# A change to a kernel

A Trainium2 kernel in Tile for eight cores. Each change is traced through the code before it is run; then its result is given, and at the end why.

## The inputs

From the reference program:

~~~python
kernel_name = 'mk_adaln_d1_jaxref_r4_254cea'
~~~

The reference program's inputs, by name, type and shape, before any split over the cores:

~~~text
L0_attn_x: bfloat16 [4, 2048, 256]
L0_attn_qkv_w: bfloat16 [256, 768]
L0_attn_qkv_b: bfloat16 [768]
L0_attn_out_w: bfloat16 [256, 256]
L0_attn_out_b: bfloat16 [256]
L0_ffn_gate_w: bfloat16 [16, 256]
L0_ffn_gate_bias: bfloat16 [16]
L0_ffn_w1: bfloat16 [16, 192, 256]
L0_ffn_w2: bfloat16 [16, 256, 192]
L0_ffn_w3: bfloat16 [16, 192, 256]
L0_ffn_ws1: bfloat16 [192, 256]
L0_ffn_ws2: bfloat16 [256, 192]
L0_ffn_ws3: bfloat16 [192, 256]
L0_c: bfloat16 [4, 256]
L0_wmod: bfloat16 [256, 1536]
~~~

## The kernel

This version passes the check below.

~~~python
import numpy as np
import ml_dtypes
from concourse import mybir
import concourse.bass as bass
BF = mybir.dt.bfloat16
F32 = mybir.dt.float32
I32 = mybir.dt.int32
ACT = mybir.ActivationFunctionType
OP = mybir.AluOpType
AX = mybir.AxisListType
B, T, D = 4, 2048, 256
H, HD = 16, 16
E, I = 16, 192
NCH = 4
MT = 26
FREE = 256
def input_shard_spec():
    ab = ("core_a", "core_b")
    return {"L0_attn_x": (ab, None, None), "L0_c": (ab, None)}
def _tables():
    bf = ml_dtypes.bfloat16
    inv = 1.0 / 10000.0 ** (np.arange(0, HD, 2, dtype=np.float32) / HD)
    fr = np.arange(T, dtype=np.float32)[:, None] * inv[None, :].astype(np.float32)
    rope = np.concatenate([np.sin(fr), np.cos(fr)], -1).astype(np.float32)
    S = rope[:, 0::2].T
    C = rope[:, 1::2].T
    C16 = np.concatenate([C, C], 0)
    S16 = np.concatenate([S, S], 0)
    tab = np.zeros((2, 128, 2, T), np.float32)
    mask = np.zeros((2, 128, 64), np.float32)
    for par in range(2):
        perm = np.concatenate(
            [np.concatenate([t * 128 + par * 64 + np.arange(64), t * 128 + (1 - par) * 64 + np.arange(64)]) for t in range(16)]
        )
        tab[par, :, 0] = np.tile(C16[:, perm], (8, 1))
        tab[par, :, 1] = np.tile(S16[:, perm], (8, 1))
        p = np.arange(64)
        mask[par, :64] = (p[:, None] <= p[None, :]).astype(np.float32)
        mask[par, 64:] = float(par)
    p = np.arange(128)
    cols = np.stack(
        [(p // 16) % 2 == 0, (p // 16) % 2 == 1, p % 32 == 16, p % 32 == 0], 1
    ).astype(np.float32)
    misc = np.zeros((128, 136), np.float32)
    misc[:, :128] = np.eye(128)
    misc[:, 128:136] = (p[:, None] // 16) == np.arange(8)[None, :]
    return tab.astype(bf), mask.astype(bf), cols, misc.astype(bf), np.eye(128, dtype=np.float32)
def kernel(tc, ins, outs):
    nc = tc.nc
    out = outs[0]
    x = ins["L0_attn_x"]
    tab, mask, cols, misc, ident32 = _tables()
    tab_d = nc.inline_tensor(tab, name="ropetab")
    mask_d = nc.inline_tensor(mask, name="masktab")
    cols_d = nc.inline_tensor(cols, name="colstab")
    misc_d = nc.inline_tensor(misc, name="misctab")
    id32_d = nc.inline_tensor(ident32, name="ident32tab")
    idx16 = np.zeros((128, 2, 16), np.int32)
    idx16[:] = 15 - np.arange(16)[None, None, :]
    idx4 = np.zeros((128, 8), np.int32)
    idx4[:] = 3 - (np.arange(8) % 4)[None, :]
    idx_d = nc.inline_tensor(np.concatenate([idx16.reshape(128, 32), idx4], 1), name="idxtab")
    comb_d = [nc.dram_tensor(f"comb_dram{c}", [E, 256], BF) for c in range(NCH)]
    from contextlib import ExitStack
    with ExitStack() as st:
        const = st.enter_context(tc.sbuf_pool(name="const", bufs=1))
        wk = st.enter_context(tc.sbuf_pool(name="wk", bufs=2))
        pp = st.enter_context(tc.sbuf_pool(name="pp", bufs=4))
        rp = st.enter_context(tc.sbuf_pool(name="rp", bufs=8))
        ps_s = st.enter_context(tc.psum_pool(name="ps_s", bufs=2))
        ps_a = st.enter_context(tc.psum_pool(name="ps_a", bufs=1))
        ps_y = st.enter_context(tc.psum_pool(name="ps_y", bufs=1))
        ps_g = st.enter_context(tc.psum_pool(name="ps_g", bufs=2))
        def gu(shape, dt, name):
            return ps_g.tile(shape, dt, name=name, tag="gu")
        pid = nc.sync.partition_id()
        par = nc.sync.snap(pid % 2)
        opar = nc.sync.snap(1 - par)
        def raw(shape, name):
            return rp.tile(shape, BF, name=name, tag="raw")
        xt = [raw([128, 4, D], f"xt{c}") for c in range(NCH)]
        xv = x[:, :, :].rearrange("b (t two i) d -> (b two) i t d", two=2, i=64)
        c_col = const.tile([128, 2], BF, name="c_col")
        nc.scalar.dma_start(out=c_col[:], in_=ins["L0_c"][0, :].rearrange("(k p) -> p k", p=128))
        wqkv = [raw([128, 768], f"wqkv{k}") for k in range(2)]
        wmod = const.tile([128, 2, 1536], BF, name="wmod")
        nc.sync.dma_start(out=xt[0][0:64], in_=xv[bass.ds(par, 1), :, 0:4, :])
        nc.sync.dma_start(out=xt[0][64:128], in_=xv[bass.ds(opar, 1), :, 0:4, :])
        nc.scalar.dma_start(out=wmod[:], in_=ins["L0_wmod"][:, :].rearrange("(k p) n -> p k n", p=128))
        for k in range(2):
            nc.scalar.dma_start(out=wqkv[k][:], in_=ins["L0_attn_qkv_w"][128 * k : 128 * k + 128, :])
        miscs = const.tile([128, 136], BF, name="miscs")
        nc.gpsimd.dma_start(out=miscs[:], in_=misc_d[:, :])
        identb = miscs[:, 0:128]
        colc = const.tile([128, 4], F32, name="colc")
        nc.gpsimd.dma_start(out=colc[:], in_=cols_d[:, :])
        brow = const.tile([1, 768], BF, name="brow")
        nc.gpsimd.dma_start(out=brow[:], in_=ins["L0_attn_qkv_b"][:].rearrange("(o n) -> o n", o=1))
        rtab = const.tile([128, 2, T], BF, name="rtab")
        tv = tab_d[:, :, :, :]
        nc.sync.dma_start(out=rtab[:, :, 0:512], in_=tv[bass.ds(par, 1), :, :, 0:512])
        for c in range(1, NCH):
            nc.sync.dma_start(out=xt[c][0:64], in_=xv[bass.ds(par, 1), :, 4 * c : 4 * c + 4, :])
            nc.sync.dma_start(out=xt[c][64:128], in_=xv[bass.ds(opar, 1), :, 4 * c : 4 * c + 4, :])
        maskt = const.tile([128, 64], BF, name="maskt")
        nc.sync.dma_start(out=maskt[:], in_=mask_d[:, :, :][bass.ds(par, 1), :, :])
        nc.sync.dma_start(out=rtab[:, :, 512:], in_=tv[bass.ds(par, 1), :, :, 512:])
        xo = const.tile([128, 8, D], BF, name="xo")
        xo_v = x[:, :, :].rearrange("b (cq tt two i) d -> (b two) tt i cq d", two=2, i=64, tt=2)
        for tt in range(2):
            nc.sync.dma_start(out=xo[64 * tt : 64 * tt + 64], in_=xo_v[bass.ds(par, 1), tt, :, :, :])
        wo_raw = const.tile([128, 2, D], BF, name="wo_raw")
        nc.gpsimd.dma_start(out=wo_raw[:], in_=ins["L0_attn_out_w"][:, :].rearrange("(k p) n -> p k n", p=128))
        obrow = const.tile([1, D], BF, name="obrow")
        nc.gpsimd.dma_start(out=obrow[:], in_=ins["L0_attn_out_b"][:].rearrange("(o n) -> o n", o=1))
        gw_raw = const.tile([16, D], BF, name="gw_raw")
        nc.gpsimd.dma_start(out=gw_raw[:], in_=ins["L0_ffn_gate_w"][:, :])
        gb16 = const.tile([128, E], BF, name="gb16")
        nc.gpsimd.dma_start(out=gb16[:], in_=ins["L0_ffn_gate_bias"][:].rearrange("(o n) -> o n", o=1).broadcast_to([128, E]))
        id32 = const.tile([128, 128], F32, name="id32")
        nc.gpsimd.dma_start(out=id32[:], in_=id32_d[:, :])
        idxt = const.tile([128, 40], I32, name="idxt")
        nc.gpsimd.dma_start(out=idxt[:], in_=idx_d[:, :])
        KE = const.tile([128, 2, T], BF, name="KE")
        KO = const.tile([128, 2, T], BF, name="KO")
        QE = const.tile([128, 2, 1024], BF, name="QE")
        QO = const.tile([128, 2, 1024], BF, name="QO")
        V = const.tile([128, 16, H, 17], BF, name="V")
        w1T = const.tile([128, 2, MT * 128], BF, name="w1T")
        w3T = const.tile([128, 2, MT * 128], BF, name="w3T")
        w2T = const.tile([128, MT, D], BF, name="w2T")
        nc.gpsimd.memset(V[:, :, :, 16:17], 1.0)
        ones1 = const.tile([1, 128], BF, name="ones1")
        nc.vector.memset(ones1[:], 1.0)
        mhalf = const.tile([128, 16], F32, name="mhalf")
        nc.gpsimd.memset(mhalf[:], -0.5)
        ctan = const.tile([128, 2], F32, name="ctan")
        nc.scalar.activation(ctan[:], c_col[:], ACT.Tanh, scale=0.5)
        csil = const.tile([128, 2], BF, name="csil")
        chalf = const.tile([128, 2], F32, name="chalf")
        nc.vector.tensor_scalar(out=chalf[:], in0=c_col[:], scalar1=0.5, scalar2=None, op0=OP.mult)
        nc.vector.scalar_tensor_tensor(out=csil[:], in0=ctan[:], scalar=1.0, in1=chalf[:], op0=OP.add, op1=OP.mult)
        csb = const.tile([128, 2, 128], BF, name="csb")
        nc.vector.tensor_copy(out=csb[:], in_=csil[:].unsqueeze(2).broadcast_to([128, 2, 128]))
        mps = gu([128, 12], F32, "mps")
        for j in range(12):
            for k in range(2):
                nc.tensor.matmul(mps[:, j : j + 1], lhsT=wmod[:, k, 128 * j : 128 * j + 128], rhs=csil[:, k : k + 1], start=(k == 0), stop=(k == 1))
        modc = const.tile([128, 12], F32, name="modc")
        nc.vector.tensor_copy(out=modc[:], in_=mps[:])
        opc = const.tile([128, 12], F32, name="opc")
        nc.vector.tensor_scalar(out=opc[:], in0=modc[:], scalar1=1.0, scalar2=None, op0=OP.add)
        sab = const.tile([128, 2], BF, name="sab")
        nc.vector.tensor_copy(out=sab[:], in_=modc[:, 0:2])
        Wp = [raw([128, 4, 256], f"Wp{k}") for k in range(2)]
        bp = const.tile([1, 4, 256], BF, name="bp")
        engs = [nc.vector, nc.scalar]
        def perm(dst, src, eng_i):
            s = src.rearrange("p (h j two) -> p h two j", h=H, two=2)
            da = dst[:, 0, :].rearrange("p (h two j) -> p h two j", h=H, two=2)
            db = dst[:, 1, :].rearrange("p (h two j) -> p h two j", h=H, two=2)
            if eng_i == 0:
                nc.vector.tensor_copy(out=da, in_=s)
                nc.vector.tensor_scalar(out=db[:, :, 0, :], in0=s[:, :, 1, :], scalar1=-1.0, scalar2=None, op0=OP.mult)
                nc.vector.tensor_copy(out=db[:, :, 1, :], in_=s[:, :, 0, :])
            else:
                nc.scalar.copy(da, s)
                nc.scalar.mul(db[:, :, 0, :], s[:, :, 1, :], -1.0)
                nc.scalar.copy(db[:, :, 1, :], s[:, :, 0, :])
        for k in range(2):
            for qk in range(2):
                perm(Wp[k][:, 2 * qk : 2 * qk + 2, :], wqkv[k][:, 256 * qk : 256 * qk + 256], k)
        for qk in range(2):
            perm(bp[:, 2 * qk : 2 * qk + 2, :], brow[:, 256 * qk : 256 * qk + 256], qk)
        bps = gu([128, 10], F32, "bps")
        for j in range(10):
            for k in range(2):
                lw = Wp[k][:, j // 2, 128 * (j % 2) : 128 * (j % 2) + 128] if j < 8 else wqkv[k][:, 512 + 128 * (j - 8) : 640 + 128 * (j - 8)]
                nc.tensor.matmul(bps[:, j : j + 1], lhsT=lw, rhs=sab[:, k : k + 1], start=(k == 0), stop=False)
            lb = bp[:, j // 2, 128 * (j % 2) : 128 * (j % 2) + 128] if j < 8 else brow[:, 512 + 128 * (j - 8) : 640 + 128 * (j - 8)]
            nc.tensor.matmul(bps[:, j : j + 1], lhsT=lb, rhs=ones1[:, 0:1], start=False, stop=True)
        bcol = const.tile([128, 10], F32, name="bcol")
        nc.vector.tensor_copy(out=bcol[:], in_=bps[:])
        bvb = const.tile([128, 2], BF, name="bvb")
        nc.vector.tensor_copy(out=bvb[:], in_=bcol[:, 8:10])
        Ws = const.tile([128, 2, 4, 256], BF, name="Ws")
        Wv = const.tile([128, 2, 256], BF, name="Wv")
        for k in range(2):
            nc.vector.tensor_scalar(out=Ws[:, k], in0=Wp[k][:], scalar1=opc[:, 2 + k : 3 + k], scalar2=None, op0=OP.mult)
            nc.vector.tensor_scalar(out=Wv[:, k], in0=wqkv[k][:, 512:768], scalar1=opc[:, 2 + k : 3 + k], scalar2=None, op0=OP.mult)
        eps5 = 1e-5
        def proj(c):
            xn = wk.tile([128, 4, D], BF, name="xn")
            mv = wk.tile([128, 4, 2], F32, name="mv")
            for t in range(4):
                s6 = wk.tile([128, 6], F32, name="s6")
                nc.vector.bn_stats(out=s6[:], in_=xt[c][:, t, :])
                nc.vector.bn_aggr(out=mv[:, t, :], in_=s6[:])
            ve = wk.tile([128, 4], F32, name="ve")
            nc.vector.tensor_scalar(out=ve[:], in0=mv[:, :, 1], scalar1=eps5, scalar2=None, op0=OP.add)
            rs = wk.tile([128, 4], F32, name="rs")
            nc.gpsimd.tensor_tensor(out=rs[:], in0=ve[:], in1=mhalf[:, 0:4], op=OP.pow)
            yield
            for t in range(4):
                nc.vector.tensor_scalar(out=xn[:, t, :], in0=xt[c][:, t, :], scalar1=mv[:, t, 0:1], scalar2=rs[:, t : t + 1], op0=OP.subtract, op1=OP.mult)
            yield
            tp = gu([128, 2, 4, 128], BF, "tp")
            for t in range(4):
                for k in range(2):
                    nc.tensor.transpose(tp[:, k, t, :], xn[:, t, 128 * k : 128 * k + 128], identb)
            cs = slice(512 * c, 512 * c + 512)
            xnT = wk.tile([128, 2, 4, 128], BF, name="xnT")
            nc.vector.tensor_copy(out=xnT[:], in_=tp[:])
            yield
            own = xnT
            rto = rtab[:, :, cs].rearrange("p s (t f) -> p s t f", t=4)
            for g in range(2):
                q1 = gu([128, 2, 4, 64], F32, "q1")
                for ab in range(2):
                    for k in range(2):
                        nc.tensor.matmul(q1[:, ab], lhsT=Ws[:, k, ab, 128 * g : 128 * g + 128], rhs=own[:, k, :, 0:64], start=(k == 0), stop=(k == 1))
                ta = wk.tile([128, 2, 256], BF, name="ta_q")
                for ab in range(2):
                    nc.vector.scalar_tensor_tensor(
                        out=ta[:, ab].rearrange("p (t f) -> p t f", t=4), in0=q1[:, ab], scalar=bcol[:, 2 * ab + g : 2 * ab + g + 1],
                        in1=rto[:, ab, :, 0:64], op0=OP.add, op1=OP.mult)
                qs = wk.tile([128, 256], BF, name="qs")
                nc.vector.tensor_tensor(out=qs[:], in0=ta[:, 0], in1=ta[:, 1], op=OP.add)
                nc.vector.tensor_scalar(out=QE[:, g, 256 * c : 256 * c + 256], in0=qs[:], scalar1=colc[:, 0:1], scalar2=None, op0=OP.mult)
                nc.vector.tensor_scalar(out=QO[:, g, 256 * c : 256 * c + 256], in0=qs[:], scalar1=colc[:, 1:2], scalar2=None, op0=OP.mult)
                yield
                ta = wk.tile([128, 2, 512], BF, name="ta_k")
                for ab in range(2):
                    k1 = gu([128, 512], F32, "k1")
                    for k in range(2):
                        nc.tensor.matmul(k1[:], lhsT=Ws[:, k, 2 + ab, 128 * g : 128 * g + 128], rhs=xnT[:, k].rearrange("p t f -> p (t f)"), start=(k == 0), stop=(k == 1))
                    nc.vector.scalar_tensor_tensor(
                        out=ta[:, ab], in0=k1[:], scalar=bcol[:, 4 + 2 * ab + g : 5 + 2 * ab + g], in1=rtab[:, ab, cs], op0=OP.add, op1=OP.mult)
                    yield
                ks = wk.tile([128, 512], BF, name="ks")
                nc.vector.tensor_tensor(out=ks[:], in0=ta[:, 0], in1=ta[:, 1], op=OP.add)
                nc.vector.tensor_scalar(out=KE[:, g, cs], in0=ks[:], scalar1=colc[:, 0:1], scalar2=colc[:, 2:3], op0=OP.mult, op1=OP.add)
                nc.vector.tensor_scalar(out=KO[:, g, cs], in0=ks[:], scalar1=colc[:, 1:2], scalar2=colc[:, 3:4], op0=OP.mult, op1=OP.add)
                yield
            for t2 in range(2):
                vp = gu([128, 2, 256], F32, "vp")
                for t in range(2):
                    tt = 4 * c + 2 * t2 + t
                    for k in range(2):
                        nc.tensor.matmul(vp[:, t], lhsT=xnT[:, k, 2 * t2 + t, :], rhs=Wv[:, k, :], start=(k == 0), stop=(k == 1))
                    nc.vector.tensor_copy(out=V[:, tt, :, 0:16], in_=vp[:, t].rearrange("p (h d) -> p h d", h=H))
                yield
        gab = const.tile([128, 2, D], F32, name="gab")
        Wo = const.tile([128, 2, D], BF, name="Wo")
        obg = const.tile([1, D], BF, name="obg")
        gwT = const.tile([128, 2, E], F32, name="gwT")
        def wprep_small():
            gp = gu([128, 2, D], F32, "gp")
            for j, off in ((0, 512), (1, 1280)):
                for k in range(2):
                    nc.tensor.matmul(gp[:, j], lhsT=csb[:, k, :], rhs=wmod[:, k, off : off + 256], start=(k == 0), stop=(k == 1))
            sg = wk.tile([128, 2, D], F32, name="sg", tag="yg")
            ag = wk.tile([128, 2, D], F32, name="ag", tag="yg")
            nc.vector.tensor_scalar(out=sg[:], in0=gp[:], scalar1=0.0, scalar2=2.0, op0=OP.is_ge, op1=OP.mult)
            nc.vector.tensor_scalar(out=sg[:], in0=sg[:], scalar1=-1.0, scalar2=None, op0=OP.add)
            nc.vector.tensor_tensor(out=ag[:], in0=sg[:], in1=gp[:], op=OP.mult)
            nc.vector.scalar_tensor_tensor(out=gab[:], in0=ag[:], scalar=0.25, in1=sg[:], op0=OP.max, op1=OP.mult)
            nc.vector.tensor_tensor(out=Wo[:], in0=wo_raw[:], in1=gab[:, 0:1, :].broadcast_to([128, 2, D]), op=OP.mult)
            yield
            op = gu([1, D], F32, "op")
            for k in range(2):
                nc.tensor.matmul(op[:], lhsT=bvb[:, k : k + 1], rhs=wo_raw[:, k, :], start=(k == 0), stop=False)
            nc.tensor.matmul(op[:], lhsT=ones1[:, 0:1], rhs=obrow[:], start=False, stop=True)
            nc.vector.tensor_tensor(out=obg[:], in0=op[:], in1=gab[0:1, 0, :], op=OP.mult)
            gt = gu([128, 2, E], BF, "gt")
            for k in range(2):
                nc.tensor.transpose(gt[:, k, :], gw_raw[:, 128 * k : 128 * k + 128], miscs[0:16, 0:16])
            nc.vector.tensor_copy(out=gwT[:], in_=gt[:])
            yield
        groups = [(0, 6), (6, 6), (12, 6), (18, 6), (24, 2)]
        def load_rows(w, ws, m0, n, name):
            r = raw([128, 6, D], name)
            if m0 < 24:
                nc.gpsimd.dma_start(out=r[:], in_=ins[w][:, :, :].flatten_outer_dims()[128 * m0 : 128 * (m0 + n), :].rearrange("(m p) h -> p m h", p=128))
            else:
                nc.gpsimd.memset(r[64:128, 1, :], 0.0)
                nc.gpsimd.dma_start(out=r[:, 0, :], in_=ins[ws][0:128, :])
                nc.gpsimd.dma_start(out=r[0:64, 1, :], in_=ins[ws][128:192, :])
            return r
        def load_cols(m0, n, name):
            r = raw([128, 2, 768], name)
            if m0 < 24:
                e0 = m0 * 128 // I
                for k in range(2):
                    nc.gpsimd.dma_start(
                        out=r[:, k, :].rearrange("p (e i) -> p e i", i=I),
                        in_=ins["L0_ffn_w2"][e0 : e0 + 4, 128 * k : 128 * k + 128, :].rearrange("e p i -> p e i"))
            else:
                nc.gpsimd.memset(r[:, :, I:256], 0.0)
                for k in range(2):
                    nc.gpsimd.dma_start(out=r[:, k, 0:I], in_=ins["L0_ffn_ws2"][128 * k : 128 * k + 128, :])
            return r
        def wprep():
            for m0, n in groups:
                r1 = load_rows("L0_ffn_w1", "L0_ffn_ws1", m0, n, "r1")
                r3 = load_rows("L0_ffn_w3", "L0_ffn_ws3", m0, n, "r3")
                r2 = load_cols(m0, n, "r2")
                for h in range(0, n, 3):
                    hn = min(3, n - h)
                    for dst, r in ((w1T, r1), (w3T, r3)):
                        tp = gu([128, 2, 3, 128], BF, "tp")
                        for i in range(hn):
                            for k in range(2):
                                nc.tensor.transpose(tp[:, k, i, :], r[:, h + i, 128 * k : 128 * k + 128], identb)
                        nc.vector.tensor_copy(out=dst[:, :, 128 * (m0 + h) : 128 * (m0 + h + hn)].rearrange("p k (i f) -> p k i f", i=hn), in_=tp[:, :, 0:hn, :])
                        yield
                    tp = gu([128, 3, 2, 128], BF, "tp")
                    for i in range(hn):
                        for k in range(2):
                            nc.tensor.transpose(tp[:, i, k, :], r2[:, k, 128 * (h + i) : 128 * (h + i) + 128], identb)
                    src = tp[:, 0:hn].rearrange("p i k f -> p i (k f)")
                    if m0 < 24:
                        nc.vector.tensor_copy(out=w2T[:, m0 + h : m0 + h + hn, :], in_=src)
                    else:
                        nc.vector.tensor_scalar(out=w2T[:, m0 + h : m0 + h + hn, :], in0=src, scalar1=0.5, scalar2=None, op0=OP.mult)
                    yield
        attn_t = {}
        def attn_units(c):
            units = []
            for g in range(2):
                for par_h, KX, QX in ((0, KE, QE), (1, KO, QO)):
                    for r0 in (0, 2):
                        hs = [(r0, 2 * r0 + par_h), (r0 + 1, 2 * (r0 + 1) + par_h)]
                        first = par_h == 0 and r0 == 0
                        last = par_h == 1 and r0 == 2
                        for kt in range(0, 4 * c, 2):
                            units.append((g, KX, QX, hs, "full", kt, first and kt == 0, False))
                        units.append((g, KX, QX, hs, "d02", 4 * c, first and c == 0, False))
                        units.append((g, KX, QX, hs, "d13", 4 * c, False, last))
            return units
        def emit_S(c, u):
            g, KX, QX, hs, kind, kt, _, _ = u
            s = ps_s.tile([128, 2, 512], F32, name="st", tag="st")
            q0 = 256 * c
            if kind == "full":
                segs = [(kt, 0, 0, 256), (kt + 1, 256, 0, 256)]
            elif kind == "d02":
                segs = [(kt, 0, 0, 256), (kt + 2, 256, 128, 128)]
            else:
                segs = [(kt + 1, 0, 64, 192), (kt + 3, 192, 192, 64)]
            for k, o, q, n in segs:
                for i, (r, _) in enumerate(hs):
                    nc.tensor.matmul(
                        s[:, i, o : o + n], lhsT=KX[32 * r : 32 * r + 32, g, 128 * k : 128 * k + 128],
                        rhs=QX[32 * r : 32 * r + 32, g, q0 + q : q0 + q + n], start=True, stop=True, skip_group_check=True)
            return s
        def emit_exp(c, u, s):
            kind = u[4]
            if kind == "full":
                p = pp.tile([128, 2, 512], BF, name="pt", tag="pt")
                nc.scalar.activation(p[:], s[:], ACT.Exp, scale=0.25)
            elif kind == "d02":
                p = pp.tile([128, 2, 512], BF, name="pt", tag="pt")
                nc.scalar.activation(p[:, :, 0:384], s[:, :, 0:384], ACT.Exp, scale=0.25)
                m = p[:, :, 0:384].rearrange("p h (a b) -> p h a b", a=3)[:, :, 0:3:2, 0:64]
                nc.vector.tensor_tensor(out=m, in0=m, in1=maskt[:].unsqueeze(1).unsqueeze(1).broadcast_to([128, 2, 2, 64]), op=OP.mult)
            else:
                p = pp.tile([128, 2, 512], BF, name="pt", tag="pt")
                nc.scalar.activation(p[:, :, 0:256], s[:, :, 0:256], ACT.Exp, scale=0.25)
                m = p[:, :, 0:256].rearrange("p h (a b) -> p h a b", a=4)[:, :, 0:4:3, :]
                nc.vector.tensor_tensor(out=m, in0=m, in1=maskt[:].unsqueeze(1).unsqueeze(1).broadcast_to([128, 2, 2, 64]), op=OP.mult)
            return p
        acc_t = {}
        def emit_AV(c, u, p):
            g, KX, QX, hs, kind, kt, first, last = u
            if first:
                acc_t[0] = ps_a.tile([128, 2, 8, 17], F32, name="acc", tag="acc")
            acc = acc_t[0]
            if kind == "full":
                ops = [(kt + j, qb, 0, 256 * j + 128 * qb) for j in range(2) for qb in range(2)]
            elif kind == "d02":
                ops = [(kt, 0, 0, 0), (kt, 1, 0, 128), (kt + 2, 1, 0, 256)]
            else:
                ops = [(kt + 1, 0, 64, 0), (kt + 1, 1, 0, 64), (kt + 3, 1, 64, 192)]
            nops = len(ops) * 2
            n = 0
            for i, (_, hh) in enumerate(hs):
                for t, qb, p0, o in ops:
                    nc.tensor.matmul(
                        acc[p0:128, qb, hh, :], lhsT=p[:, i, o : o + 128 - p0], rhs=V[:, t, 8 * g + hh, :],
                        start=(first and n == 0), stop=(last and n == nops - 1), skip_group_check=True)
                    n += 1
            if last:
                if g == 0:
                    attn_t[c] = wk.tile([128, 2, D], BF, name="attn")
                rec = wk.tile([128, 2, 8], F32, name="rec")
                nc.vector.reciprocal(out=rec[:], in_=acc[:, :, :, 16])
                nc.vector.tensor_tensor(
                    out=attn_t[c][:, :, 128 * g : 128 * g + 128].rearrange("p q (h d) -> p q h d", h=8), in0=acc[:, :, :, 0:16],
                    in1=rec[:].unsqueeze(3).broadcast_to([128, 2, 8, 16]), op=OP.mult)
        x1_t, h2T_t, cb_t = {}, {}, {}
        mt = lambda name, shape=[128, 32], dt=F32: wk.tile(shape, dt, name=name)
        def post(c):
            at = attn_t[c]
            aT = wk.tile([128, 2, 2, 128], BF, name="aT")
            tp = gu([128, 2, 2, 128], BF, "tp")
            for k in range(2):
                for qb in range(2):
                    nc.tensor.transpose(tp[:, k, qb, :], at[:, qb, 128 * k : 128 * k + 128], identb)
            nc.vector.tensor_copy(out=aT[:], in_=tp[:])
            yield
            pj = gu([128, 2, D], F32, "pj")
            for qb in range(2):
                for k in range(2):
                    nc.tensor.matmul(pj[:, qb], lhsT=aT[:, k, qb, :], rhs=Wo[:, k, :], start=(k == 0), stop=False)
                nc.tensor.matmul(pj[:, qb], lhsT=ones1[:], rhs=obg[:], start=False, stop=True)
            x1 = wk.tile([128, 2, D], F32, name="x1", bufs=3)
            x1_t[c] = x1
            nc.vector.tensor_tensor(out=x1[:], in0=pj[:], in1=xo[:, 2 * c : 2 * c + 2, :], op=OP.add)
            mv = mt("mv2", [128, 2, 2])
            for qb in range(2):
                s6 = mt("s62", [128, 6])
                nc.vector.bn_stats(out=s6[:], in_=x1[:, qb, :])
                nc.vector.bn_aggr(out=mv[:, qb, :], in_=s6[:])
            ve = mt("ve2", [128, 2])
            nc.vector.tensor_scalar(out=ve[:], in0=mv[:, :, 1], scalar1=eps5, scalar2=None, op0=OP.add)
            rs = mt("rs2", [128, 2])
            nc.gpsimd.tensor_tensor(out=rs[:], in0=ve[:], in1=mhalf[:, 0:2], op=OP.pow)
            yield
            h2 = wk.tile([128, 2, D], F32, name="h2", bufs=1)
            for qb in range(2):
                nc.vector.tensor_scalar(out=h2[:, qb, :], in0=x1[:, qb, :], scalar1=mv[:, qb, 0:1], scalar2=rs[:, qb : qb + 1], op0=OP.subtract, op1=OP.mult)
            yield
            tf = gu([128, 2, 2, 128], F32, "tf")
            for k in range(2):
                for qb in range(2):
                    nc.tensor.transpose(tf[:, k, qb, :], h2[:, qb, 128 * k : 128 * k + 128], id32[:])
            h2f = wk.tile([128, 2, 256], F32, name="h2f", bufs=1)
            h2T = wk.tile([128, 2, 256], BF, name="h2T", bufs=3)
            h2T_t[c] = h2T
            for k in range(2):
                nc.vector.tensor_scalar(
                    out=h2f[:, k, :], in0=tf[:, k].rearrange("p a b -> p (a b)"), scalar1=opc[:, 8 + k : 9 + k], scalar2=modc[:, 6 + k : 7 + k], op0=OP.mult, op1=OP.add)
            nc.vector.tensor_copy(out=h2T[:], in_=h2f[:])
            yield
            lg = gu([128, 2, E], F32, "lg")
            for qb in range(2):
                for k in range(2):
                    nc.tensor.matmul(lg[:, qb], lhsT=h2f[:, k, 128 * qb : 128 * qb + 128], rhs=gwT[:, k, :], start=(k == 0), stop=(k == 1))
            th = mt("th", [128, 2, E])
            nc.scalar.activation(th[:], lg[:], ACT.Tanh, scale=0.5)
            yield
            v = nc.vector
            sc = mt("sc", [128, 2, E])
            v.tensor_scalar(out=sc[:], in0=th[:], scalar1=0.5, scalar2=0.5, op0=OP.mult, op1=OP.add)
            sb = mt("sb", [128, 8, 4])
            v.tensor_tensor(out=sb[:].rearrange("p (q a) b -> p q (a b)", q=2), in0=sc[:], in1=gb16[:].unsqueeze(1).broadcast_to([128, 2, E]), op=OP.add)
            def keyed(src, n, bits, code, name):
                k1 = mt(name + "k1", [128, n], I32)
                v.tensor_scalar(out=k1[:], in0=src.bitcast(I32), scalar1=31, scalar2=bits, op0=OP.arith_shift_right, op1=OP.bitwise_and)
                v.tensor_tensor(out=k1[:], in0=k1[:], in1=code, op=OP.bitwise_xor)
                k2 = mt(name + "k2", [128, n], I32)
                v.tensor_scalar(out=k2[:], in0=src.bitcast(I32), scalar1=-1 - bits, scalar2=None, op0=OP.bitwise_and)
                k3 = mt(name + "k3", [128, n], I32)
                v.tensor_tensor(out=k3[:], in0=k2[:], in1=k1[:], op=OP.bitwise_or)
                return k3[:].bitcast(F32)
            sbp = sb[:].rearrange("p g (a b) -> p g a b", b=2)
            mx = mt("mx", [128, 8, 2])
            sm = mt("sm", [128, 8, 2])
            v.tensor_tensor(out=mx[:], in0=sbp[:, :, :, 0], in1=sbp[:, :, :, 1], op=OP.max)
            v.tensor_tensor(out=sm[:], in0=sbp[:, :, :, 0], in1=sbp[:, :, :, 1], op=OP.add)
            t1 = mt("t1", [128, 8])
            t2 = mt("t2", [128, 8])
            gs = mt("gs", [128, 8])
            v.tensor_tensor(out=t1[:], in0=mx[:, :, 0], in1=mx[:, :, 1], op=OP.add)
            v.tensor_tensor(out=t2[:], in0=sm[:, :, 0], in1=sm[:, :, 1], op=OP.max)
            v.tensor_tensor(out=gs[:], in0=t1[:], in1=t2[:], op=OP.max)
            gk = keyed(gs[:], 8, 3, idxt[:, 32:40], "g").rearrange("p (q a b) -> p q a b", q=2, a=2)
            gmx = mt("gmx", [128, 2, 2])
            gmn = mt("gmn", [128, 2, 2])
            v.tensor_tensor(out=gmx[:], in0=gk[:, :, :, 0], in1=gk[:, :, :, 1], op=OP.max)
            v.tensor_tensor(out=gmn[:], in0=gk[:, :, :, 0], in1=gk[:, :, :, 1], op=OP.min)
            u1 = mt("u1", [128, 2])
            u2 = mt("u2", [128, 2])
            v.tensor_tensor(out=u1[:], in0=gmx[:, :, 0], in1=gmx[:, :, 1], op=OP.min)
            v.tensor_tensor(out=u2[:], in0=gmn[:, :, 0], in1=gmn[:, :, 1], op=OP.max)
            sec = mt("sec", [128, 2])
            v.tensor_tensor(out=sec[:], in0=u1[:], in1=u2[:], op=OP.max)
            em = mt("em", [128, 8])
            v.tensor_tensor(out=em[:].rearrange("p (q a) -> p q a", q=2), in0=gk.rearrange("p q a b -> p q (a b)"), in1=sec[:].unsqueeze(2).broadcast_to([128, 2, 4]), op=OP.is_ge)
            pen = mt("pen", [128, 8])
            v.tensor_scalar(out=pen[:], in0=em[:], scalar1=-1.0, scalar2=1e30, op0=OP.add, op1=OP.mult)
            yield
            ek = keyed(sb[:].rearrange("p g e -> p (g e)"), 32, 15, idxt[:, 0:32], "e").rearrange("p (g e) -> p g e", e=4)
            mm = mt("mm", [128, 8, 4])
            v.tensor_tensor(out=mm[:], in0=ek, in1=em[:].unsqueeze(2).broadcast_to([128, 8, 4]), op=OP.mult)
            v.tensor_tensor(out=mm[:], in0=mm[:], in1=pen[:].unsqueeze(2).broadcast_to([128, 8, 4]), op=OP.add)
            m8 = mt("m8", [128, 2, 8])
            mmq = mm[:].rearrange("p (q a) e -> p q (a e)", q=2)
            for qb in range(2):
                v.max(out=m8[:, qb, :], in_=mmq[:, qb, :])
            sl = mt("sl", [128, 2, E])
            v.tensor_tensor(out=sl[:], in0=mmq, in1=m8[:, :, 3:4].broadcast_to([128, 2, E]), op=OP.is_ge)
            v.tensor_tensor(out=sl[:], in0=sl[:], in1=sc[:], op=OP.mult)
            ws = mt("wsum", [128, 2])
            v.tensor_reduce(out=ws[:], in_=sl[:], axis=AX.X, op=OP.add)
            v.tensor_scalar(out=ws[:], in0=ws[:], scalar1=1e-20, scalar2=None, op0=OP.add)
            wr = mt("wr", [128, 2])
            v.reciprocal(out=wr[:], in_=ws[:])
            cm = wk.tile([128, 2, E], BF, name="cm")
            for qb in range(2):
                v.tensor_scalar(out=cm[:, qb, :], in0=sl[:, qb, :], scalar1=wr[:, qb : qb + 1], scalar2=1.25, op0=OP.mult, op1=OP.mult)
            yield
            ct = gu([16, 2, 128], BF, "ct")
            for qb in range(2):
                nc.tensor.transpose(ct[:, qb, :], cm[:, qb, :], identb)
            cT = wk.tile([16, 256], BF, name="cT")
            nc.vector.tensor_copy(out=cT[:].rearrange("p (q f) -> p q f", q=2), in_=ct[:])
            nc.sync.dma_start(out=comb_d[c][:, :], in_=cT[:])
            cv = comb_d[c][:, :].rearrange("(j two) (o f) -> two o j f", two=2, o=1)
            cb_t[c] = []
            for j0 in range(0, 8, 2):
                cb = raw([128, 6, 256], "cb")
                cb_t[c].append(cb)
                cbv = cb[:].rearrange("p (j m) f -> p m j f", m=3)
                js = slice(j0, j0 + 2)
                nc.sync.dma_start(out=cbv[:, 0], in_=cv[0][:, js].broadcast_to([128, 2, 256]))
                nc.sync.dma_start(out=cbv[0:64, 1], in_=cv[0][:, js].broadcast_to([64, 2, 256]))
                nc.sync.dma_start(out=cbv[64:128, 1], in_=cv[1][:, js].broadcast_to([64, 2, 256]))
                nc.sync.dma_start(out=cbv[:, 2], in_=cv[1][:, js].broadcast_to([128, 2, 256]))
            yield
        order = [24, 25] + list(range(24))
        def moe(c):
            h2T = h2T_t[c]
            y = ps_y.tile([128, 2, D], F32, name="y", tag="y")
            for n, m in enumerate(order):
                b = gu([128, 2, 256], F32, "gub")
                for j, w in ((0, w1T), (1, w3T)):
                    for k in range(2):
                        nc.tensor.matmul(b[:, j], lhsT=w[:, k, 128 * m : 128 * m + 128], rhs=h2T[:, k, :], start=(k == 0), stop=(k == 1))
                t = wk.tile([128, 256], F32, name="tm", bufs=3)
                nc.scalar.activation(t[:], b[:, 0], ACT.Tanh, scale=0.5)
                a = wk.tile([128, 256], BF, name="am", bufs=3)
                nc.vector.scalar_tensor_tensor(out=a[:], in0=t[:], scalar=1.0, in1=b[:, 0], op0=OP.add, op1=OP.mult)
                hh = wk.tile([128, 256], BF, name="hm", bufs=3)
                nc.vector.tensor_tensor(out=hh[:], in0=a[:], in1=b[:, 1], op=OP.mult)
                if m < 24:
                    h3 = wk.tile([128, 256], BF, name="hc", bufs=3)
                    nc.vector.tensor_tensor(out=h3[:], in0=hh[:], in1=cb_t[c][m // 6][:, m % 6, :], op=OP.mult)
                else:
                    h3 = hh
                for qb in range(2):
                    nc.tensor.matmul(y[:, qb], lhsT=h3[:, 128 * qb : 128 * qb + 128], rhs=w2T[:, m, :],
                                     start=(n == 0 and qb == 0), stop=(n == MT - 1 and qb == 1), skip_group_check=True)
                yield
            yg = wk.tile([128, 2, D], F32, name="yg")
            nc.vector.tensor_tensor(out=yg[:], in0=y[:], in1=gab[:, 1:2, :].broadcast_to([128, 2, D]), op=OP.mult)
            mine = wk.tile([128, 2, D], BF, name="mine", bufs=2)
            nc.vector.tensor_tensor(out=mine[:], in0=yg[:], in1=x1_t[c][:], op=OP.add)
            every = wk.tile([128, 8, 2, D], BF, name="every", bufs=1)
            with tc.collective(replica_groups=[list(range(8))], shared_outs=[every[:]], sems=1) as cc:
                inc = cc.remote_dma_broadcast_einops(every[:], mine[:], remote_sem=cc.sems[0], repeat="R p q f -> S p R q f")
                cc.wait_inc(cc.sems[0], inc, acquire=[every[:]])
            for r in range(8):
                ov = out[r // 2].rearrange("(cq tt two i) d -> two tt i cq d", two=2, i=64, tt=2)
                for tt in range(2):
                    nc.sync.dma_start(out=ov[r % 2, tt, :, 2 * c : 2 * c + 2, :], in_=every[64 * tt : 64 * tt + 64, r, :, :])
            yield
        def drain(gens):
            for g in gens:
                for _ in g:
                    pass
        def chain(gens):
            for g in gens:
                yield from g
        def attention(c, bgs, nbg):
            units = attn_units(c)
            n = len(units)
            bg = chain(bgs)
            done = 0.0
            S = {0: emit_S(c, units[0])}
            P = {}
            for i in range(n):
                if i + 1 < n:
                    S[i + 1] = emit_S(c, units[i + 1])
                P[i] = emit_exp(c, units[i], S.pop(i))
                if i >= 1:
                    emit_AV(c, units[i - 1], P.pop(i - 1))
                while done < (i + 1) * nbg / n:
                    next(bg, None)
                    done += 1
            emit_AV(c, units[n - 1], P.pop(n - 1))
            for _ in bg:
                pass
        drain([proj(0)])
        attention(0, [proj(1)], 14)
        attention(1, [proj(2), wprep_small(), wprep(), post(0)], 14 + 2 + 21 + 8)
        attention(2, [proj(3), post(1), moe(0)], 14 + 8 + 27)
        attention(3, [post(2), moe(1), moe(2)], 8 + 54)
        drain([post(3), moe(3)])
~~~

## The check

Each version is built for the chip and then run in the instruction-level simulator with its race detector on. The run must end, and the outputs must be finite and agree with the reference within bounds. A version can fail by a data race, a semaphore race, a deadlock, NaN or inf, wrong values, a read of memory that it has not written, or a refusal by the build. The simulator fills memory that was never written with NaN and refuses most reads of bytes that still belong to an earlier tile. Tile gives a tile its slot at its first write; tiles of one tag take their slots in the order in which the code first writes them, while other ready work may be reordered; a deadlock over slots is found when the kernel is built.

## Change 1, to the kernel above

~~~diff
--- before.py
+++ after.py
@@ -27,6 +27,7 @@
     C16 = np.concatenate([C, C], 0)
     S16 = np.concatenate([S, S], 0)
     tab = np.zeros((2, 128, 2, T), np.float32)
+    big = 3.0e38
     mask = np.zeros((2, 128, 64), np.float32)
     for par in range(2):
         perm = np.concatenate(
@@ -35,8 +36,8 @@
         tab[par, :, 0] = np.tile(C16[:, perm], (8, 1))
         tab[par, :, 1] = np.tile(S16[:, perm], (8, 1))
         p = np.arange(64)
-        mask[par, :64] = (p[:, None] <= p[None, :]).astype(np.float32)
-        mask[par, 64:] = float(par)
+        mask[par, :64] = big * (p[:, None] <= p[None, :])
+        mask[par, 64:] = big * par
     p = np.arange(128)
     cols = np.stack(
         [(p // 16) % 2 == 0, (p // 16) % 2 == 1, p % 32 == 16, p % 32 == 0], 1
@@ -363,12 +364,12 @@
                 p = pp.tile([128, 2, 512], BF, name="pt", tag="pt")
                 nc.scalar.activation(p[:, :, 0:384], s[:, :, 0:384], ACT.Exp, scale=0.25)
                 m = p[:, :, 0:384].rearrange("p h (a b) -> p h a b", a=3)[:, :, 0:3:2, 0:64]
-                nc.vector.tensor_tensor(out=m, in0=m, in1=maskt[:].unsqueeze(1).unsqueeze(1).broadcast_to([128, 2, 2, 64]), op=OP.mult)
+                nc.vector.tensor_tensor(out=m, in0=m, in1=maskt[:].unsqueeze(1).unsqueeze(1).broadcast_to([128, 2, 2, 64]), op=OP.min)
             else:
                 p = pp.tile([128, 2, 512], BF, name="pt", tag="pt")
                 nc.scalar.activation(p[:, :, 0:256], s[:, :, 0:256], ACT.Exp, scale=0.25)
                 m = p[:, :, 0:256].rearrange("p h (a b) -> p h a b", a=4)[:, :, 0:4:3, :]
-                nc.vector.tensor_tensor(out=m, in0=m, in1=maskt[:].unsqueeze(1).unsqueeze(1).broadcast_to([128, 2, 2, 64]), op=OP.mult)
+                nc.vector.tensor_tensor(out=m, in0=m, in1=maskt[:].unsqueeze(1).unsqueeze(1).broadcast_to([128, 2, 2, 64]), op=OP.min)
             return p
         acc_t = {}
         def emit_AV(c, u, p):
@@ -532,26 +533,35 @@
         order = [24, 25] + list(range(24))
         def moe(c):
             h2T = h2T_t[c]
-            y = ps_y.tile([128, 2, D], F32, name="y", tag="y")
-            for n, m in enumerate(order):
-                b = gu([128, 2, 256], F32, "gub")
-                for j, w in ((0, w1T), (1, w3T)):
-                    for k in range(2):
-                        nc.tensor.matmul(b[:, j], lhsT=w[:, k, 128 * m : 128 * m + 128], rhs=h2T[:, k, :], start=(k == 0), stop=(k == 1))
-                t = wk.tile([128, 256], F32, name="tm", bufs=3)
-                nc.scalar.activation(t[:], b[:, 0], ACT.Tanh, scale=0.5)
-                a = wk.tile([128, 256], BF, name="am", bufs=3)
-                nc.vector.scalar_tensor_tensor(out=a[:], in0=t[:], scalar=1.0, in1=b[:, 0], op0=OP.add, op1=OP.mult)
-                hh = wk.tile([128, 256], BF, name="hm", bufs=3)
-                nc.vector.tensor_tensor(out=hh[:], in0=a[:], in1=b[:, 1], op=OP.mult)
-                if m < 24:
-                    h3 = wk.tile([128, 256], BF, name="hc", bufs=3)
-                    nc.vector.tensor_tensor(out=h3[:], in0=hh[:], in1=cb_t[c][m // 6][:, m % 6, :], op=OP.mult)
-                else:
-                    h3 = hh
-                for qb in range(2):
-                    nc.tensor.matmul(y[:, qb], lhsT=h3[:, 128 * qb : 128 * qb + 128], rhs=w2T[:, m, :],
-                                     start=(n == 0 and qb == 0), stop=(n == MT - 1 and qb == 1), skip_group_check=True)
+            y = None
+            B, H3 = {}, {}
+            for n in range(MT + 2):
+                if n < MT:
+                    m = order[n]
+                    b = gu([128, 2, 256], F32, "gub")
+                    for j, w in ((0, w1T), (1, w3T)):
+                        for k in range(2):
+                            nc.tensor.matmul(b[:, j], lhsT=w[:, k, 128 * m : 128 * m + 128], rhs=h2T[:, k, :], start=(k == 0), stop=(k == 1))
+                    t = wk.tile([128, 256], F32, name="tm", bufs=3)
+                    nc.scalar.activation(t[:], b[:, 0], ACT.Tanh, scale=0.5)
+                    a = wk.tile([128, 256], BF, name="am", bufs=3)
+                    nc.vector.tensor_tensor(out=a[:], in0=b[:, 0], in1=b[:, 1], op=OP.mult)
+                    h3 = wk.tile([128, 256], BF, name="hc", bufs=4)
+                    if m < 24:
+                        hh = wk.tile([128, 256], BF, name="hm", bufs=3)
+                        nc.gpsimd.scalar_tensor_tensor(out=hh[:], in0=t[:], scalar=1.0, in1=cb_t[c][m // 6][:, m % 6, :], op0=OP.add, op1=OP.mult)
+                        nc.vector.tensor_tensor(out=h3[:], in0=a[:], in1=hh[:], op=OP.mult)
+                    else:
+                        nc.vector.scalar_tensor_tensor(out=h3[:], in0=t[:], scalar=1.0, in1=a[:], op0=OP.add, op1=OP.mult)
+                    H3[n] = h3
+                if n >= 2:
+                    m = order[n - 2]
+                    if y is None:
+                        y = ps_y.tile([128, 2, D], F32, name="y", tag="y")
+                    h3 = H3.pop(n - 2)
+                    for qb in range(2):
+                        nc.tensor.matmul(y[:, qb], lhsT=h3[:, 128 * qb : 128 * qb + 128], rhs=w2T[:, m, :],
+                                         start=(n == 2 and qb == 0), stop=(n == MT + 1 and qb == 1), skip_group_check=True)
                 yield
             yg = wk.tile([128, 2, D], F32, name="yg")
             nc.vector.tensor_tensor(out=yg[:], in0=y[:], in1=gab[:, 1:2, :].broadcast_to([128, 2, D]), op=OP.mult)
@@ -573,28 +583,52 @@
         def chain(gens):
             for g in gens:
                 yield from g
-        def attention(c, bgs, nbg):
-            units = attn_units(c)
-            n = len(units)
-            bg = chain(bgs)
-            done = 0.0
-            S = {0: emit_S(c, units[0])}
+        class Stream:
+            def __init__(self, gens, start, end, steps):
+                self.g, self.start, self.end, self.steps, self.done = chain(gens), start, end, steps, 0
+            def run(self, i):
+                if i < self.start:
+                    return
+                want = self.steps if i + 1 >= self.end else self.steps * (i + 1 - self.start) / (self.end - self.start)
+                while self.done < want:
+                    self.done += 1
+                    next(self.g, None)
+                if i + 1 >= self.end:
+                    for _ in self.g:
+                        pass
+        drain([proj(0)])
+        units = []
+        base = []
+        for c in range(NCH):
+            base.append(len(units))
+            units += [(c,) + u for u in attn_units(c)]
+        n = len(units)
+        nu = [16, 32, 48, 64]
+        NP, NM = 14, MT + 3
+        streams = [
+            Stream([proj(1)], 0, base[1] - 2, NP),
+            Stream([proj(2), wprep_small(), wprep()], base[1], base[2] - 2, NP + 2 + 21),
+            Stream([post(0)], base[1] + 4, base[2] - 2, 8),
+            Stream([proj(3)], base[2], base[2] + 24, NP),
+            Stream([post(1)], base[2] + 4, base[2] + 20, 8),
+            Stream([moe(0)], base[2] + 8, base[3], NM),
+            Stream([post(2)], base[3] + 4, base[3] + 24, 8),
+            Stream([moe(1), moe(2)], base[3], n, 2 * NM),
+        ]
+        with tc.manual_schedule(engines={mybir.EngineType.PE}):
+            S = {0: emit_S(0, units[0][1:])}
             P = {}
             for i in range(n):
+                c, u = units[i][0], units[i][1:]
+                P[i] = emit_exp(c, u, S.pop(i))
+                late = i >= 1 and units[i - 1][7]
+                if i >= 1 and not late:
+                    emit_AV(units[i - 1][0], units[i - 1][1:], P.pop(i - 1))
                 if i + 1 < n:
-                    S[i + 1] = emit_S(c, units[i + 1])
-                P[i] = emit_exp(c, units[i], S.pop(i))
-                if i >= 1:
-                    emit_AV(c, units[i - 1], P.pop(i - 1))
-                while done < (i + 1) * nbg / n:
-                    next(bg, None)
-                    done += 1
-            emit_AV(c, units[n - 1], P.pop(n - 1))
-            for _ in bg:
-                pass
-        drain([proj(0)])
-        attention(0, [proj(1)], 14)
-        attention(1, [proj(2), wprep_small(), wprep(), post(0)], 14 + 2 + 21 + 8)
-        attention(2, [proj(3), post(1), moe(0)], 14 + 8 + 27)
-        attention(3, [post(2), moe(1), moe(2)], 8 + 54)
+                    S[i + 1] = emit_S(units[i + 1][0], units[i + 1][1:])
+                for st_ in streams:
+                    st_.run(i)
+                if late:
+                    emit_AV(units[i - 1][0], units[i - 1][1:], P.pop(i - 1))
+            emit_AV(units[n - 1][0], units[n - 1][1:], P.pop(n - 1))
         drain([post(3), moe(3)])
~~~

### Trace

1. The diff, in order.
 - `_tables`: `mask` now holds 0 or 3.0e38 instead of 0 or 1.
 - `emit_exp`: the two masking operations on tag `pt` go from `OP.mult` to `OP.min`.
 - `moe`: the y matmuls trail by two trips. `y` (tag `y`) is created at n=2. `a` becomes the product of both halves of `b`. A GpSimd `scalar_tensor_tensor` writes `hm` from `t` and `cb`. `hc` gets four buffers, and the dict `H3` carries tiles across trips.
 - Driver: the `attention` calls become one unit list with eight `Stream` objects under `tc.manual_schedule` on PE. S(i+1) now follows AV(i-1), except that the AV of a first unit follows the streams.

2. Mask. Does 3.0e38 survive bf16? The largest finite bf16 is about 3.39e38, so it stays finite. min(exp, 3e38) returns exp for any ordinary score, and min(exp, 0) is 0 since exp is not negative. The values match the former product.

3. MoE arithmetic. The old chain was (t+1)·b0·b1·cb. The new one is (b0·b1)·((t+1)·cb), the same product with different bf16 roundings. `nc.vector.tensor_tensor(out=a[:], in0=b[:, 0], in1=b[:, 1]...)` takes two tensor inputs from PSUM. The Trainium skill's PSUM page warns that a VectorE instruction may take at most one tensor input from PSUM: given two, trn2 reads the second as zeros without an error. The old chain always paired one PSUM half with an SBUF tile, so this operand combination is new. On a chip that reading gives a = 0, and the expert term vanishes. A build check or the simulator could treat it otherwise; the lines do not show which. This stays an open fault.

4. GpSimd operands. `t`, `cb` and `hm` all come from SBUF pools, so the ban on GpSimd touching PSUM is not met here.

5. MoE delay. At n=0 and n=1 only H3[0] and H3[1] are made. At n=2, H3[2] is made and H3[0] consumed with start. At n=27 (MT+1), H3[25] is consumed with stop. At most three `hc` tiles are live against four buffers. Trips number 28, plus a final yield, which is 29 = NM. This closes.

6. Unit counts. `attn_units(c)` gives 8·(2c+2): 16, 32, 48, 64. So base = 0, 16, 48, 96 and n = 160.

7. S and AV order. At i=0, exp(0) is followed by S(1). At i=1, exp(1), S(2), and AV(0), which is first, after the streams. With two `st` slots, S(i+1) needs the slot of S(i-1), whose exp was emitted a trip earlier. At i=16 unit 15 is last, and AV(15) comes before S(17) and the streams; AV(16), first of the next accumulator, follows the streams at i=17, after the reciprocal and multiply that free `acc`. No cycle appears.

8. Does each projection finish before its S? `proj(1)` ends at 14, so it is flushed at i=13; S(16) comes at i=15. `proj(2)` is in a stream flushed at i=45; S(48) comes at i=47. `proj(3)` is spread from 48 to 72 and flushed at i=71, while chunk 3's first S is emitted at i=95. These hold.

9. Are the weights of `post(0)` ready? Formerly the chain was `proj(2), wprep_small(), wprep(), post(0)`, strictly in that order. Now `Stream([proj(2), wprep_small(), wprep()], base[1], base[2] - 2, ...)` and `Stream([post(0)], base[1] + 4, base[2] - 2, 8)` advance side by side.
 - `proj` yields 3 + 2·4 + 2 = 13 times, against NP = 14. The 14th `next` therefore runs the first part of `wprep_small`, which writes `gab` and `Wo`; the 15th writes `obg` and `gwT`.
 - That stream has start 16, end 46 and 37 steps, so want = 37·(i-15)/30. Reaching a 14th `next` needs want > 13, so i-15 > 10.54, which first happens at i=26. The 15th needs i-15 > 11.35, so i=27.
 - `post(0)` has start 20, end 46 and 8 steps, so want = 8·(i-19)/26. At i=20 want is 0.31, so the first `next` transposes `at`. At i=21 and 22 want is 0.62 and 0.92, with no further step. At i=23 want is 1.23, so the second `next` runs.

10. What the second `next` reads: `nc.tensor.matmul(pj[:, qb], lhsT=aT[:, k, qb, :], rhs=Wo[:, k, :]...)`, then `rhs=obg[:]`. At i=23 the weight stream's want is 37·8/30 = 9.87, so ten steps have run and `proj(2)` is still in progress. Is `Wo` written elsewhere? Its only writer is `nc.vector.tensor_tensor(out=Wo[:], ...)` in `wprep_small`; the only writer of `obg` is there too. Both tiles are created when their `const.tile` lines run, but no instruction issued up to i=23 writes them.

11. Could dependency tracking put the write first? It orders accesses by issue order. The matmul at i=23 precedes the write at i=26, which makes that write a later overwrite, not the source. PE also keeps its issue order under `manual_schedule`. The read therefore lands on bytes never written, or on a tile that has no slot yet. `gwT` escapes: `post(0)`'s fifth step needs want > 4, so i-19 > 13, i=33, after i=27.

12. Remaining places. `post(1)` starts at 52 and `moe(0)` at 56, both after the flush at i=45, so their weights exist. For `raw`'s eight slots, the cb tiles of `post(0)` come at i=42 beside one held `xt[3]` and one weight group: 4 + 1 + 3 = 8; later groups wait on transposes issued earlier on PE. `post(1)`'s four cb tiles fit after `proj(3)` has consumed `xt[3]`.

13. Weighing. The early read of `Wo` and `obg` is fixed by build-time arithmetic and holds on every schedule. The double PSUM input of `a` is a second fault, met later, at i=56, unless a builder check refuses it. The slot-less read could also be reported during the build, as a cycle or a refusal, but its nature is a read before any write. The forecast is a failure by reading unwritten memory.

Verdict before the run: it reads memory that it has not written, or goes out of bounds (chance of passing: 4 in 100).

### Result

The version was refused by the build.

~~~text
AssertionError: tensor_tensor: in0 and in1 cannot both be in PSUM; an instruction reads at most one non-scalar input from PSUM (copy one to SBUF first)
~~~

## Trying a fix

Step 3 found it: the message's in0 and in1 are `b[:, 0]` and `b[:, 1]`, both in PSUM. Each product now pairs one half with SBUF, keeping the GpSimd product. Steps 9 to 11 show the hidden early read, so `wprep_small()` goes first.

~~~diff
--- before.py
+++ after.py
@@ -546,12 +546,12 @@
                     nc.scalar.activation(t[:], b[:, 0], ACT.Tanh, scale=0.5)
                     a = wk.tile([128, 256], BF, name="am", bufs=3)
-                    nc.vector.tensor_tensor(out=a[:], in0=b[:, 0], in1=b[:, 1], op=OP.mult)
                     h3 = wk.tile([128, 256], BF, name="hc", bufs=4)
                     if m < 24:
                         hh = wk.tile([128, 256], BF, name="hm", bufs=3)
                         nc.gpsimd.scalar_tensor_tensor(out=hh[:], in0=t[:], scalar=1.0, in1=cb_t[c][m // 6][:, m % 6, :], op0=OP.add, op1=OP.mult)
-                        nc.vector.tensor_tensor(out=h3[:], in0=a[:], in1=hh[:], op=OP.mult)
+                        nc.vector.tensor_tensor(out=a[:], in0=hh[:], in1=b[:, 0], op=OP.mult)
                     else:
-                        nc.vector.scalar_tensor_tensor(out=h3[:], in0=t[:], scalar=1.0, in1=a[:], op0=OP.add, op1=OP.mult)
+                        nc.vector.scalar_tensor_tensor(out=a[:], in0=t[:], scalar=1.0, in1=b[:, 0], op0=OP.add, op1=OP.mult)
+                    nc.vector.tensor_tensor(out=h3[:], in0=a[:], in1=b[:, 1], op=OP.mult)
                     H3[n] = h3
                 if n >= 2:
@@ -608,5 +608,5 @@
         streams = [
             Stream([proj(1)], 0, base[1] - 2, NP),
-            Stream([proj(2), wprep_small(), wprep()], base[1], base[2] - 2, NP + 2 + 21),
+            Stream([wprep_small(), proj(2), wprep()], base[1], base[2] - 2, NP + 2 + 21),
             Stream([post(0)], base[1] + 4, base[2] - 2, 8),
             Stream([proj(3)], base[2], base[2] + 24, NP),
~~~

Each Vector product now has one PSUM input and the same factors. At i=16 the stream's target is 37/30, so both `wprep_small` steps run before `post(0)` reads `Wo` and `obg` at i=23; `proj(2)` is still flushed at i=45. No tile is added. The risks are a refusal of the GpSimd `scalar_tensor_tensor`, a slot cycle on `raw` under the fixed PE order, and bf16 rounding. A pass is more likely than not. Chance of passing: 66 in 100.

The patched version was refused by the build.

~~~text
ValueError: I-1978: Engine Pool is invalid for TensorScalarPtr instruction. Must be DVE. A scalar_tensor_tensor runs only on the Vector engine (DVE), and the compiler refuses the program. Use nc.vector.scalar_tensor_tensor
~~~

### A second try, on top of the first

The first fault is gone: the operand assertion no longer appears, and another one that it hid now shows. Error I-1978 says that Pool is invalid for the TensorScalarPtr instruction, and that a `scalar_tensor_tensor` runs only on the Vector engine. The change put one on Pool: `nc.gpsimd.scalar_tensor_tensor(out=hh[:], in0=t[:], scalar=1.0, ...)`, which each `moe` call issues for its 24 routed blocks, `m < 24`. The shared blocks and every other `scalar_tensor_tensor` already use `nc.vector`; the remaining Pool arithmetic is `tensor_tensor` with `OP.pow`, which the original also has. A repair that keeps this grouping has to supply (t+1) times `cb` on an allowed engine. Moving that one call to `nc.vector` keeps the rounding. Splitting it into two Pool `tensor_tensor` calls would add an instruction.

~~~diff
--- before.py
+++ after.py
@@ -549,5 +549,5 @@
                     if m < 24:
                         hh = wk.tile([128, 256], BF, name="hm", bufs=3)
-                        nc.gpsimd.scalar_tensor_tensor(out=hh[:], in0=t[:], scalar=1.0, in1=cb_t[c][m // 6][:, m % 6, :], op0=OP.add, op1=OP.mult)
+                        nc.vector.scalar_tensor_tensor(out=hh[:], in0=t[:], scalar=1.0, in1=cb_t[c][m // 6][:, m % 6, :], op0=OP.add, op1=OP.mult)
                         nc.vector.tensor_tensor(out=a[:], in0=hh[:], in1=b[:, 0], op=OP.mult)
                     else:
~~~

The call now names the only engine that the message allows, with both tensor inputs in SBUF and an output of the same type, so the refusal goes away. Tiles and PE order are unchanged, and the delayed y matmuls and the streams stay. What remains is what the build had not reached: a slot cycle on `raw`, where the count reaches exactly eight, the collective inside `manual_schedule`, and the bounds under new bf16 roundings. A pass is likely. Chance of passing: 79 in 100.

The patched version passed the check.

The run confirms that the patched version builds, ends and agrees within bounds; it was not run on a chip. The patch cures both refused instructions. It gives up the change's GpSimd share of `moe`, whose product is back on `nc.vector`; the mask, the delayed y matmuls and the streams stay. Putting `wprep_small()` first repairs the early read by the trace's count, but no run tested that hunk alone.

## Why change 1 failed

Two operand and engine rules decide the case. First, one VectorE instruction reads at most one tensor input from PSUM; the first message and the Trainium skill's PSUM page both give this limit. `gu` allocates `b` from `ps_g`, a PSUM pool, so its two halves may not be multiplied directly. The starting kernel paired `b[:, 0]` with `t` and `b[:, 1]` with `a`, both SBUF tiles.

Second, a `scalar_tensor_tensor` belongs to the Vector engine alone, whatever memory its operands lie in. That rule rests on the second message. The starting kernel issued all of these on `nc.vector` and gave GpSimd only `tensor_tensor` arithmetic.

The early read of `Wo` and `obg` is a third, different fault, counted in the code but shown by no run. The starting kernel kept it away by one chain in which `wprep_small()` ended before `post(0)` began.

The trace in hindsight. Step 3 found the line and quoted the skill's limit, but left it open: "A build check or the simulator could treat it otherwise". Step 13 then ranked it second because it was "met later, at i=56", as though both faults were found in trip order. The first message is an assertion on the operands of one instruction, which needs no run. The page itself speaks of zeros without an error, so that the build refuses the instruction rests on the message.

Step 4 asked of the GpSimd instruction only where its operands lie. It did not ask whether that engine takes the instruction at all, and the second message shows that it does not.

Steps 9 to 11 recount correctly: `post(0)` takes its second step at i=23, while `Wo` is first written at i=26 and `obg` at i=27. The assertion comes from `moe(0)`, which starts at i=56, so issuing the early read did not by itself stop the build. What it would have led to later is not shown. In the patched version both steps of `wprep_small()` run at i=16.

To carry over. When a change re-pairs the tensor inputs of a VectorE instruction, trace each input to its pool and count those from PSUM; two break the operand limit. When it moves an instruction to GpSimd, check that the engine takes that instruction as well as where the operands lie. A build refusal on either comes ahead of any fault that needs a run.
